# A change to a kernel

A Trainium2 kernel in raw Bass. Each change is traced through the code before it is run; then its result is given, and at the end why.

## The inputs

From the reference program:

~~~python
kernel_name = 'mk_gps_d1_gnn_r8_c06a70'
~~~

The reference program's inputs, by name, type and shape:

~~~text
x: float32 [6250, 512]
src: int32 [100000]
dst: int32 [100000]
L0_gnn_W_src: float32 [512, 512]
L0_gnn_b_src: float32 [512]
L0_gnn_W_dst: float32 [512, 512]
L0_gnn_b_dst: float32 [512]
L0_gnn_W_val: float32 [512, 512]
L0_gnn_b_val: float32 [512]
L0_gnn_attn_l: float32 [8, 64]
L0_gnn_attn_r: float32 [8, 64]
L0_mix_W_qkv: float32 [512, 1536]
L0_mix_random_matrix: float32 [64, 32]
L0_mix_W_out: float32 [512, 512]
L0_mix_b_out: float32 [512]
L0_ffn_Wr: float32 [512, 8]
L0_ffn_W1: float32 [8, 512, 256]
L0_ffn_W2: float32 [8, 256, 512]
~~~

## The kernel

This version passes the check below. Parts that the changes do not touch are left out, as marked.

~~~python
from contextlib import ExitStack
import numpy as np
import concourse.bass as bass
from concourse import mybir
F32 = mybir.dt.float32
I32 = mybir.dt.int32
U16 = mybir.dt.uint16
U32 = mybir.dt.uint32
BF16 = mybir.dt.bfloat16
ALU = mybir.AluOpType
ACT = mybir.ActivationFunctionType
AX = mybir.AxisListType
P = 128
N, D, E = 6250, 512, 100000
H, HF = 8, 64
HD = 32
X, XF = 8, 256
KC = D // P
NT = -(-N // P)
NP = NT * P
CH = 16
CJ = -(-E // (P * CH))
ET = CH * CJ
EP = ET * P
CL = CJ * P
ST = ET + NT - 1
BIG = 1.0e30
ROUND = 1.5 * 2.0 ** 23
NEG_SLOPE = 0.2
LN_EPS = 1e-5
U = 16
SETUP_DMAS, WEIGHT_DMAS, EXPERT_DMAS = 9, 8, 6
assert ST % U == 0 and NT % 2 == 1
SEMAPHORES = (
    "dst_scan_in", "dst_stepped", "el_idx", "el_in0", "el_in1", "el_kept", "el_stored", "ends_tp",
    "er_add", "er_hot", "er_hot_t", "er_mm", "er_split", "er_tp", "ex_exp", "ex_g", "ex_gelu",
    "ex_hmm", "ex_hs", "ex_ht", "ex_htp", "ex_lg", "ex_nmax", "ex_out", "ex_st0", "ex_st1", "ex_tp",
    "ex_x0", "ex_x1", "ex_xn", "ex_xt", "ex_ymm", "experts_in", "fin_st0", "fin_st1", "fold_mm",
    "fold_out", "fold_v", "g_in", "g_mm", "g_out", "ident_ready", "jn_1", "jn_2", "jn_3", "jn_a0",
# ... lines 40 to 42 left out
    "pj_kmin", "pj_kv", "pj_kva", "pj_mv", "pj_mvs", "pj_q", "pj_qexp", "pj_qf", "pj_qmin",
    "pj_st0", "pj_st1", "pj_tp", "pj_v", "pj_vout", "pj_x0", "pj_x1", "pj_xn", "pj_xt", "r_zeroed",
    "row_back", "row_in", "row_v", "sc_mm", "sc_out", "sc_tp", "sc_x0", "sc_x1", "sc_xn", "sc_xt",
    "scan_done", "scan_ends", "scan_v", "setup_in", "sm", "sm_diff", "src_stepped", "st_agg",
    "st_kept", "st_rstd", "st_seen", "st_sqrt", "st_var", "st_x0", "st_x1", "step_idx", "step_mm",
    "step_pv", "tab_begun", "tab_d", "tab_k", "tab_mm", "tab_ready", "tile_out", "tile_sum",
    "tp_el", "tp_el_out", "tp_m", "tp_m_out", "v_set", "weights_in")
def turns(eng, body, n=NT, u=2):
    for j in range(u):
        body(j, j, 0)
    with eng.Fori(1, n // u) as i:
        for j in range(u):
            body(i * u + j, j, i)
    for t in range(n // u * u, n):
        body(t, t % u, t // u)
def wait_past(eng, sem, t, lag):
    if not isinstance(t, int) or t >= lag:
        eng.wait_ge(sem, t + (1 - lag))
def later(t, lag):
    return not isinstance(t, int) or t >= lag
def gps_layer(nc, x, src_cols, dst_cols, dst_rows, w_src, b_src, w_dst, b_dst, w_val, b_val, attn_l,
              attn_r, w_qk_t, w_v, r_mat, w_out, b_out, w_r, w_1, w_2, out):
    el_table = nc.dram_tensor("el_table", (NP, H), F32, kind="Internal").ap()
    v_table = nc.dram_tensor("v_table", (NP, D), F32, kind="Internal").ap()
    x_mix = nc.dram_tensor("x_mix", (NP, D), F32, kind="Internal").ap()
    agg = nc.dram_tensor("agg", (NP, D + H), F32, kind="Internal").ap()
    x_mid = nc.dram_tensor("x_mid", (NP, D), F32, kind="Internal").ap()
    def rows(dram, t):
        return dram[bass.ds(t * P, P), :]
    with ExitStack() as ctx:
        def sb(name, shape, dt=F32):
            return ctx.enter_context(nc.sbuf_tensor(name, shape, dt))
        def sem(name):
            return ctx.enter_context(nc.semaphore(name))
        ident = sb("ident", [P, P])
        ident_b = sb("ident_b", [P, P], BF16)
        col_no = sb("col_no", [P, P])
        ones = sb("ones", [P, P])
        zeros = sb("zeros", [1, D])
        src_of = sb("src_of", [P, ET], I32)
        dst_of = sb("dst_of", [P, ET], I32)
        dst_f = sb("dst_f", [P, ET])
        dst_local = sb("dst_local", [P, ST])
        src_step = sb("src_step", [P, ST], I32)
        el_er = sb("el_er", [P, NT, 2 * H])
        er_parts = sb("er_parts", [P, NT, 3, H], BF16)
        er_rest = sb("er_rest", [P, NT, H])
        k_tab = sb("k_tab", [1, ST], U16)
        d_tab = sb("d_tab", [1, ST], U16)
# ... lines 92 to 95 left out
        small = sb("small", [P, 64])
        ARENA = 41400
        arena = sb("arena", [P, ARENA])
        def at(off, *shape, dt=None):
            n = int(np.prod(shape))
            assert off + n <= ARENA, (off, shape)
            v = arena[:, off:off + n]
            if dt is not None:
                v = v.bitcast(dt)
            if len(shape) == 2:
                v = v.rearrange("p (a b) -> p a b", a=shape[0])
            elif len(shape) == 3:
                v = v.rearrange("p (a b c) -> p a b c", a=shape[0], b=shape[1])
            return v
# ... lines 110 to 140 left out
        s_w = at(0, KC, D)
# ... lines 142 to 149 left out
        s_d = at(13200, ST)
        s_io = at(14200, ST)
        s_last = at(15200, ET)
        d128 = sb("d128", [P, ST])
        qn = [kf.rearrange("p (c t) -> p c t", c=2), ex[:, 1, :].rearrange("p (c t) -> p c t", c=2)]
        o = 0
        vg = at(o, U, D); o += U * D
        pv = at(o, 2, D + H); o += 2 * (D + H)
        hot = at(o, 2, P); o += 2 * P
        fin = at(o, 2, D + H); o += 2 * (D + H)
        assert o <= 2 * CL
        o = 0
# ... lines 162 to 170 left out
        ht = at(o, 2, D); o += 2 * D
        dy = at(o, 2, D); o += 2 * D
        assert o <= ARENA
        hot_b = sb("hot_b", [P, 2, P], BF16)
        hot_t = sb("hot_t", [P, 2, P], BF16)
        idx = sb("idx", [P, U], I32)
        idx_el = sb("idx_el", [P, 2, CH], I32)
        got_el = sb("got_el", [P, 2, CH, H])
        thr = sb("thr", [P, 1])
# ... lines 180 to 200 left out
        er_flat = er_parts[:].rearrange("p t i h -> p (t i h)")
        e_er_flat = e_er.rearrange("p k h -> p (k h)")
        e_el_flat = e_el.rearrange("p k h -> p (k h)")
        bank = [ctx.enter_context(nc.psum_tensor(f"bank{i}", [P, D], F32)) for i in range(7)]
        bank_b = ctx.enter_context(nc.psum_tensor("bank_b", [P, 2 * D], BF16))
        sems = {}
        def s(name):
            if name not in sems:
                sems[name] = sem(name)
            return sems[name]
# ... lines 211 to 214 left out
        def apart(eng, sem_, value):
            if not isinstance(value, int):
                value = eng.to_reg(value)
                eng.wait_ge(s("p_set"), 1)
            eng.wait_ge(sem_, value)
        def by_chunk(w):
            return w.rearrange("(c p) n -> p c n", p=P)
        def bcast(row_ap):
            return row_ap.broadcast_to([P, row_ap.shape[-1]])
        @block.sync
        def _(sp):
            for dst, src in ((src_of[:], src_cols), (dst_of[:], dst_cols), (s_w, by_chunk(w_src)),
                             (s_w2, by_chunk(w_dst)), (s_al, bcast(attn_l)), (s_ar, bcast(attn_r)),
                             (s_bs, bcast(b_src)), (s_bd, bcast(b_dst)),
                             (s_last[0:NT - 1, :].bitcast(I32), dst_cols[P - 1:P, :].broadcast_to([NT - 1, ET]))):
                sp.dma_start(dst, src).then_inc(s("setup_in"), 16)
            def stats(t, slot, r):
                wait_past(sp, s("st_seen"), t, 2)
                sp.dma_start(xs[:, slot, :], rows(x, t)).then_inc(s(f"st_x{slot}"), 16)
            turns(sp, stats)
            sp.wait_ge(s("r_zeroed"), 1)
            for dst, src in ((r_diag[0:HF, 0:HD], r_mat), (r_diag[HF:P, HD:2 * HD], r_mat),
                             (s_wqt, by_chunk(w_qk_t)), (wv, by_chunk(w_val)), (wmv, by_chunk(w_v)),
                             (wo, by_chunk(w_out)), (bv_all, bcast(b_val)), (bo_all, bcast(b_out))):
                sp.dma_start(dst, src).then_inc(s("weights_in"), 16)
            sp.wait_ge(s("st_seen"), NT)
            def scores(t, slot, r):
                wait_past(sp, s("sc_xn"), t, 2)
                sp.dma_start(xs[:, slot, :], rows(x, t)).then_inc(s(f"sc_x{slot}"), 16)
# ... lines 244 to 246 left out
            def proj(t, slot, r):
                wait_past(sp, s("pj_xn"), t, 2)
                sp.dma_start(xs[:, slot, :], rows(x, t)).then_inc(s(f"pj_x{slot}"), 16)
                if later(t, 1):
                    sp.wait_ge(s("pj_vout"), t)
                    sp.dma_start(rows(v_table, t - 1), vs[:, 1 - slot, :]).then_inc(s(f"pj_st{1 - slot}"), 16)
# ... lines 253 to 256 left out
            def mix(t, slot, r):
                wait_past(sp, s("mx_xb"), t, 2)
                sp.dma_start(xs[:, slot, :], rows(x, t)).then_inc(s(f"mx_x{slot}"), 16)
                if later(t, 1):
                    sp.wait_ge(s("mx_out"), t)
                    sp.dma_start(rows(x_mix, t - 1), vs[:, 1 - slot, :]).then_inc(s(f"mx_st{1 - slot}"), 16)
# ... lines 263 to 279 left out
            def join(t, slot, r):
                wait_past(sp, s("jn_x"), t, 2)
                sp.dma_start(da[:, slot, :], rows(agg, t)).then_inc(s(f"jn_a{slot}"), 16)
                sp.dma_start(db[:, slot, :], rows(x_mix, t)).then_inc(s(f"jn_b{slot}"), 16)
                if later(t, 1):
                    sp.wait_ge(s("jn_x"), t)
                    sp.dma_start(rows(x_mid, t - 1), dx[:, 1 - slot, :]).then_inc(s(f"jn_st{1 - slot}"), 16)
# ... lines 287 to 292 left out
            def moe(t, slot, r):
                wait_past(sp, s("ex_out"), t, 2)
                sp.dma_start(dx[:, slot, :], rows(x_mid, t)).then_inc(s(f"ex_x{slot}"), 16)
                if later(t, 1):
                    sp.wait_ge(s("ex_out"), t)
                    sp.dma_start(rows(out, t - 1), dy[:, 1 - slot, :]).then_inc(s(f"ex_st{1 - slot}"), 16)
# ... lines 299 to 304 left out
        def _(pool):
            kw = dict(allow_small_or_imprecise_dtypes=True)
            pool.memset(ident[:], 0.0).then_inc(s("p_set"), 1)
            pool.memset(ones[:], 1.0).then_inc(s("p_set"), 1)
            pool.memset(zeros[:], 0.0).then_inc(s("p_set"), 1)
            pool.wait_ge(s("p_set"), 1)
            pool.affine_select(out=ident[:], in_=ident[:], compare_op=ALU.not_equal, fill=1.0, base=0,
                               pattern=[[-1, P]], channel_multiplier=1).then_inc(s("p_set"), 1)
            pool.iota(col_no[:], [[1, P]], base=0, channel_multiplier=0, **kw).then_inc(s("p_set"), 1)
            pool.iota(thr[:], [[0, 1]], base=P, channel_multiplier=P, **kw).then_inc(s("p_set"), 1)
            pool.iota(s_io, [[1, ST]], base=0, channel_multiplier=0, **kw).then_inc(s("p_set"), 1)
            pool.iota(real_row[:], [[P, NT]], base=0, channel_multiplier=1, **kw).then_inc(s("p_row"), 1)
            pool.wait_ge(s("p_row"), 1)
            pool.tensor_scalar(real_row[:], real_row[:], float(N), None, ALU.is_lt).then_inc(s("p_set"), 1)
            pool.memset(r_diag, 0.0).then_inc(s("r_zeroed"), 1)
            pool.memset(kvt_diag, 0.0).then_inc(s("p_set"), 1)
            pool.memset(ks_diag, 0.0).then_inc(s("p_set"), 1)
            pool.memset(at_acc, 0.0).then_inc(s("p_set"), 1)
            pool.wait_ge(s("setup_in"), SETUP_DMAS * 16)
            pool.wait_ge(s("el_stored"), 16)
            def keep(t, slot, r):
                pool.wait_ge(s(f"el_in{slot}"), (r + 1) * (16 * CH))
                pool.tensor_copy(e_el_flat[:, bass.ds(t * P, P)], got_el[:, slot].rearrange("p c h -> p (c h)"))\
                    .then_inc(s("el_kept"), 1)
            def gather(t, slot, r):
                wait_past(pool, s("el_kept"), t, 2)
                pool.tensor_copy(idx_el[:, slot, :], src_of[:, bass.ds(t * CH, CH)])\
                    .then_inc(s("el_idx"), 1)
                apart(pool, s("el_idx"), t + 1)
                for c in range(CH):
                    pool.indirect_dma_start(got_el[:, slot, c, :], None, el_table,
                                            bass.IndirectOffsetOnAxis(ap=idx_el[:, slot, c:c + 1], axis=0))\
                        .then_inc(s(f"el_in{slot}"), 16)
                if later(t, 1):
                    keep(t - 1, 1 - slot, (r - 1 if slot == 0 else r))
            turns(pool, gather, CJ)
            keep(CJ - 1, (CJ - 1) % 2, (CJ - 1) // 2)
            for name, n in (("pj_st0", NT // 2 + 1), ("pj_st1", NT // 2), ("mx_st0", NT // 2 + 1), ("mx_st1", NT // 2)):
                pool.wait_ge(s(name), 16 * n)
            pool.wait_ge(s("src_stepped"), ST)
            pool.wait_ge(s("p_ready"), 1)
            def values(t, j, r):
                if j % 8 == 0:
                    wait_past(pool, s("step_pv"), t, 9)
                    pool.tensor_copy(idx[:, j:j + 8], src_step[:, bass.ds(t, 8)]).then_inc(s("step_idx"), 1)
                    apart(pool, s("step_idx"), r * (U // 8) + (j // 8 + 1))
                if later(t, U):
                    apart(pool, s("step_pv"), t + (1 - U))
                pool.indirect_dma_start(vg[:, j, :], None, v_table,
                                        bass.IndirectOffsetOnAxis(ap=idx[:, j:j + 1], axis=0))\
                    .then_inc(gathered[j], 16)
            turns(pool, values, ST, U)
        @block.scalar
        def _(act):
            act.wait_ge(s("fold_mm"), KC)
            for c in range(KC):
                act.activation(wqk[:, c, :], bank[c][:], ACT.Copy).then_inc(s("fold_out"), 1)
            act.wait_ge(s("st_var"), 1)
            act.activation(rstd[:], rstd[:], ACT.Sqrt).then_inc(s("st_sqrt"), 1)
            def scores(t, slot, r):
                act.wait_ge(s("sc_tp"), t + 1)
                wait_past(act, s("sc_mm"), t, 2)
                act.activation(xt[:, slot, :], bank[slot][:], ACT.Copy).then_inc(s("sc_xt"), 1)
            turns(act, scores)
            act.wait_ge(s("sc_mm"), NT)
            def proj(t, slot, r):
                act.wait_ge(s("pj_tp"), t + 1)
                wait_past(act, s("pj_q"), t, 2)
                act.activation(xt[:, slot, :], bank[slot][:], ACT.Copy).then_inc(s("pj_xt"), 1)
                act.wait_ge(s("pj_mv"), t + 1)
                act.activation(mv, bank[3][:], ACT.Copy).then_inc(s("pj_mvs"), 1)
                act.wait_ge(s("pj_kmin"), t + 1)
                act.activation(ex[:, 0, :], ex[:, 0, :], ACT.Exp).then_inc(s("pj_kexp"), 1)
                act.wait_ge(s("pj_qmin"), t + 1)
                act.activation(ex[:, 1, :], ex[:, 1, :], ACT.Exp).then_inc(s("pj_qexp"), 1)
            turns(act, proj)
            act.wait_ge(s("g_mm"), 1)
            for c in range(2):
                act.activation(g_mat[:, c, :], bank[c][:], ACT.Copy).then_inc(s("g_out"), 1)
            def expand(t, slot, r):
                k = act.value_load(k_tab[0:1, bass.ds(t, 1)], min_val=0, max_val=ET - 1)
                act.activation(src_step[:, bass.ds(t, 1)], src_of[:, bass.ds(k, 1)], ACT.Copy).then_inc(s("src_stepped"), 1)
                act.wait_ge(s("er_tp"), t + 1)
                wait_past(act, s("er_mm"), t, 2)
                act.activation(hot_t[:, slot, :], bank_b[:, slot * D:slot * D + P], ACT.Copy).then_inc(s("er_hot_t"), 1)
            turns(act, expand, ST)
            for g in range(-(-CJ // 4)):
                n = min(4, CJ - 4 * g)
                act.wait_ge(s("tp_el"), g + 1)
                act.activation(t_el[:, g * D:g * D + n * P], bank[g % 4][:, 0:n * P], ACT.Copy).then_inc(s("tp_el_out"), 1)
            m_flat = e_m.rearrange("p k h -> p (k h)")
            for g in range(-(-CJ // 4)):
                n = min(4, CJ - 4 * g)
                act.wait_ge(s("tp_m"), g + 1)
                act.activation(m_flat[:, 4 * g * P:(4 * g + n) * P], bank[g % 4][:, 0:n * P], ACT.Copy).then_inc(s("tp_m_out"), 1)
            act.wait_ge(s("sm_diff"), 1)
            act.activation(e_el, e_el, ACT.Exp).then_inc(s("p_ready"), 1)
            def finish(t, slot, r):
                act.wait_ge(s("tile_sum"), t + 1)
                if later(t, 2):
                    act.wait_ge(s(f"fin_st{slot}"), r * 16)
                act.activation(fin[:, slot, 0:D], bank[0][:], ACT.Copy)
                act.activation(fin[:, slot, D:D + H], bank[1][:, 0:H], ACT.Copy).then_inc(s("tile_out"), 1)
                act.wait_ge(s("tile_out"), t + 1)
                act.dma_start(rows(agg, t), fin[:, slot, :]).then_inc(s(f"fin_st{slot}"), 16)
# ... lines 410 to 412 left out
            def moe(t, slot, r):
                act.wait_ge(s("ex_tp"), t + 1)
                if later(t, 2):
                    act.wait_ge(s("ex_hmm"), 4 * t - 4)
                act.activation(dt_[:, slot, :], bank[slot][:], ACT.Copy).then_inc(s("ex_xt"), 1)
                act.wait_ge(s("ex_nmax"), t + 1)
                act.activation(pr[:], lg[:], ACT.Exp, bias=nmax[:], accum_out=psum_[:]).then_inc(s("ex_exp"), 1)
                for q in range(4):
                    act.wait_ge(s("ex_hmm"), 4 * t + (q + 1))
                    if q >= 2 or later(t, 1):
                        act.wait_ge(s("ex_htp"), 4 * t + (q - 1))
                    act.activation(hs[:, q % 2, :], bank[2 + q % 2][:], ACT.Gelu).then_inc(s("ex_gelu"), 1)
            turns(act, moe)
        @block.vector
        def _(dve):
            dve.wait_ge(s("p_set"), 11)
            dve.tensor_copy(ident_b[:], ident[:]).then_inc(s("ident_ready"), 1)
            dve.memset(mean_var[:], 0.0).then_inc(s("v_set"), 1)
            dve.wait_ge(s("setup_in"), SETUP_DMAS * 16)
            dve.tensor_copy(dst_f[:], dst_of[:]).then_inc(s("v_set"), 1)
            R_ = NT - 1
            dve.tensor_copy(s_last[0:R_, :], s_last[0:R_, :].bitcast(I32)).then_inc(s("v_set"), 1)
            dve.wait_ge(s("v_set"), 3)
            dve.tensor_scalar(s_d[0:R_, 0:ET], s_last[0:R_, :], thr[0:R_, :], None, ALU.is_lt).then_inc(s("v_set"), 1)
            dve.wait_ge(s("v_set"), 4)
            dve.tensor_reduce(small[0:R_, 0:1], s_d[0:R_, 0:ET], AX.X, ALU.add).then_inc(s("v_set"), 1)
            dve.wait_ge(s("v_set"), 5)
            dve.scalar_tensor_tensor(small[0:R_, 1:2], thr[0:R_, :], 1.0 / P, small[0:R_, 0:1], ALU.mult, ALU.add)\
                .then_inc(s("v_set"), 1)
            dve.wait_ge(s("v_set"), 6)
            dve.tensor_scalar(s_cnt[0:R_, :], s_io[0:R_, :], small[0:R_, 1:2], None, ALU.is_ge).then_inc(s("tab_begun"), 1)
            n = 0
            for w, a, b, lo in ((s_w, s_al, s_bs, 0), (s_w2, s_ar, s_bd, H)):
# ... lines 446 to 483 left out
            def stats(t, slot, r):
                dve.wait_ge(s(f"st_x{slot}"), (r + 1) * 16)
                wait_past(dve, s("st_agg"), t, 1)
                dve.bn_stats(bn[:], xs[:, slot, :]).then_inc(s("st_seen"), 1)
                wait_past(dve, s("st_kept"), t, 1)
                apart(dve, s("st_seen"), t + 1)
                dve.bn_aggr(ag[:], bn[:]).then_inc(s("st_agg"), 1)
                dve.wait_ge(s("st_agg"), t + 1)
                dve.tensor_copy(mv_flat[:, bass.ds(t * 2, 2)], ag[:]).then_inc(s("st_kept"), 1)
# ... lines 493 to 498 left out
            def normed(out_, in_, t):
                return dve.tensor_scalar(out_, in_, mv_flat[:, bass.ds(t * 2, 1)], rstd[:, bass.ds(t, 1)],
                                         ALU.subtract, ALU.mult)
            def score_out(t, slot):
                dve.wait_ge(s("sc_mm"), t + 1)
                dve.tensor_tensor(el_er_flat[:, bass.ds(t * 2 * H, 2 * H)], bank[2 + slot][:, 0:2 * H], blr, ALU.add).then_inc(s("sc_out"), 1)
            def scores(t, slot, r):
                dve.wait_ge(s(f"sc_x{slot}"), (r + 1) * 16)
                wait_past(dve, s("sc_tp"), t, 1)
                normed(xn, xs[:, slot, :], t).then_inc(s("sc_xn"), 1)
                if later(t, 1):
                    score_out(t - 1, 1 - slot)
# ... lines 511 to 515 left out
                dve.tensor_copy(er_parts[:, :, i, :], rest).then_inc(s("er_split"), 1)
                dve.wait_ge(s("er_split"), 2 * i + 1)
                if i < 2:
                    dve.tensor_tensor(er_rest[:], rest, er_parts[:, :, i, :], ALU.subtract).then_inc(s("er_split"), 1)
                    dve.wait_ge(s("er_split"), 2 * i + 2)
            dve.wait_ge(s("weights_in"), WEIGHT_DMAS * 16)
            def kv_add(t):
                dve.wait_ge(s("pj_kv"), t + 1)
                wait_past(dve, s("pj_kva"), t, 1)
                dve.tensor_tensor(at_acc, at_acc, bank[6][:, 0:KC * HF + 2], ALU.add).then_inc(s("pj_kva"), 1)
# ... lines 526 to 567 left out
            def mix(t, slot, r):
# ... lines 569 to 575 left out
                dve.wait_ge(s("mx_norm"), t + 1)
                dve.tensor_scalar(ex[:, 0, :], bank[slot][:, 0:2 * P], 1e-6, None, ALU.add).then_inc(s("mx_n1"), 1)
                dve.wait_ge(s("mx_n1"), t + 1)
                dve.reciprocal(ex[:, 0, :], ex[:, 0, :]).then_inc(s("mx_n2"), 1)
# ... lines 580 to 585 left out
                dve.tensor_tensor(vs[:, slot, :], vs[:, slot, :], bank[2 + slot][:], ALU.add).then_inc(s("mx_out"), 1)
            turns(dve, mix)
            dve.memset(e_er, 0.0).then_inc(s("er_add"), 1)
            def er_add(t, slot):
                k = dve.value_load(k_tab[0:1, bass.ds(t, 1)], min_val=0, max_val=ET - 1)
                dve.wait_ge(s("er_mm"), t + 1)
                dve.wait_ge(s("er_add"), t + 1)
                dve.tensor_tensor(e_er_flat[:, bass.ds(k * H, H)], e_er_flat[:, bass.ds(k * H, H)], bank[slot][:, 0:H],
                                  ALU.add).then_inc(s("er_add"), 1)
            def expand(t, slot, r):
                k = dve.value_load(k_tab[0:1, bass.ds(t, 1)], min_val=0, max_val=ET - 1)
                dve.tensor_tensor(dst_local[:, bass.ds(t, 1)], dst_f[:, bass.ds(k, 1)], d128[:, bass.ds(t, 1)],
                                  ALU.subtract).then_inc(s("dst_stepped"), 1)
                dve.wait_ge(s("dst_stepped"), t + 1)
                wait_past(dve, s("er_tp"), t, 2)
                dve.tensor_scalar(hot_b[:, slot, :], col_no[:], dst_local[:, bass.ds(t, 1)], None, ALU.is_equal)\
                    .then_inc(s("er_hot"), 1)
                if later(t, 1):
                    er_add(t - 1, 1 - slot)
            turns(dve, expand, ST)
            er_add(ST - 1, (ST - 1) % 2)
            dve.wait_ge(s("dst_scan_in"), 16 * CH)
            dve.tensor_tensor(t_pen[:, 1:CL], dst_scan[:, 1:CL], dst_scan[:, 0:CL - 1], ALU.not_equal).then_inc(s("scan_v"), 1)
            dve.tensor_copy(edge_first[:, 0:1], dst_scan[:, 0:1])
            dve.tensor_copy(edge_first[:, 1:2], dst_scan[:, CL - 1:CL])
            dve.memset(t_pen[:, 0:1], 0.0)
            dve.memset(t_pen[:, CL:CL + 1], 0.0).then_inc(s("scan_v"), 1)
            dve.wait_ge(s("scan_v"), 2)
            dve.tensor_scalar(t_pen[:, 1:CL], t_pen[:, 1:CL], -BIG, None, ALU.mult).then_inc(s("scan_v"), 1)
            dve.wait_ge(s("scan_v"), 3)
            dve.wait_ge(s("tp_el_out"), -(-CJ // 4))
            dve.tensor_tensor_scan(t_run, t_pen[:, 0:CL], t_el, -BIG, ALU.add, ALU.max).then_inc(s("scan_v"), 1)
            dve.wait_ge(s("scan_v"), 4)
            dve.tensor_copy(edge_first[:, 2:3], t_run[:, CL - 1:CL]).then_inc(s("scan_ends"), 1)
            def R(i):
                return row[0:1, i, :]
            FIRST, LAST, RUN, CONN, WHOLE, PEN_IN, PEN_W, OUT_, IN_, PEN_INB, PEN_WB = range(11)
            hc = lambda a: a.rearrange("o (h c) -> o h c", c=CH)
            n = 0
            def link(ins):
                nonlocal n
                n += 1
                ins.then_inc(s("row_v"), 1)
                dve.wait_ge(s("row_v"), n)
# ... lines 630 to 647 left out
            dve.tensor_copy(col[:, 0:1], bank[6][:, 0:1]).then_inc(s("scan_v"), 1)
            dve.wait_ge(s("scan_v"), 5)
            dve.tensor_tensor_scan(t_run, t_pen[:, 0:CL], t_el, col[:, 0:1], ALU.add, ALU.max).then_inc(s("scan_v"), 1)
# ... lines 651 to 654 left out
            dve.tensor_copy(edge_first[:, 3:4], t_el[:, 0:1]).then_inc(s("scan_ends"), 1)
# ... lines 656 to 662 left out
            dve.tensor_copy(col[:, 1:2], bank[6][:, 0:1]).then_inc(s("scan_v"), 1)
            dve.wait_ge(s("scan_v"), 8)
            dve.tensor_tensor_scan(t_el[:, ::-1], t_pen[:, 1:CL + 1][:, ::-1], t_run[:, ::-1], col[:, 1:2], ALU.add, ALU.max)\
                .then_inc(s("scan_done"), 1)
            dve.wait_ge(s("er_add"), ST + 1)
            dve.wait_ge(s("el_kept"), CJ)
            dve.tensor_tensor(e_el, e_el, e_er, ALU.add).then_inc(s("sm"), 1)
            dve.wait_ge(s("sm"), 1)
            dve.scalar_tensor_tensor(e_el, e_el, NEG_SLOPE, e_el, ALU.mult, ALU.max).then_inc(s("sm"), 1)
            dve.wait_ge(s("tp_m_out"), -(-CJ // 4))
            dve.tensor_tensor(e_m, e_m, e_er, ALU.add).then_inc(s("sm"), 1)
            dve.wait_ge(s("sm"), 3)
            dve.scalar_tensor_tensor(e_m, e_m, NEG_SLOPE, e_m, ALU.mult, ALU.max).then_inc(s("sm"), 1)
            dve.wait_ge(s("sm"), 4)
            dve.tensor_tensor(e_el, e_el, e_m, ALU.subtract).then_inc(s("sm_diff"), 1)
            dve.wait_ge(s("p_ready"), 1)
            def step(t, j, r):
                k = dve.value_load(k_tab[0:1, bass.ds(t, 1)], min_val=0, max_val=ET - 1)
                b = j % 2
                wait_past(dve, s("step_mm"), t, 2)
                dve.tensor_scalar(hot[:, b, :], col_no[:], dst_local[:, bass.ds(t, 1)], None, ALU.is_equal)
                dve.tensor_copy(pv[:, b, D:D + H], e_el_flat[:, bass.ds(k * H, H)])
                dve.wait_ge(gathered[j], (r + 1) * 16)
                dve.tensor_tensor(pv[:, b, 0:D].rearrange("p (h f) -> p h f", h=H),
                                  vg[:, j, :].rearrange("p (h f) -> p h f", h=H),
                                  e_el_flat[:, bass.ds(k * H, H)].unsqueeze(2).broadcast_to([P, H, HF]),
                                  ALU.mult).then_inc(s("step_pv"), 1)
            turns(dve, step, ST, U)
            def join(t, slot, r):
# ... lines 692 to 696 left out
                dve.tensor_tensor(dn.rearrange("p (h f) -> p h f", h=H), da[:, slot, 0:D].rearrange("p (h f) -> p h f", h=H),
                                  den[:].unsqueeze(2).broadcast_to([P, H, HF]), ALU.mult).then_inc(s("jn_3"), 1)
                dve.wait_ge(s("jn_3"), t + 1)
                dve.wait_ge(s(f"jn_b{slot}"), (r + 1) * 16)
# ... lines 701 to 720 left out
                def link(ins):
                    nonlocal n
                    n += 1
                    ins.then_inc(s("ex_g"), 1)
                    apart(dve, s("ex_g"), t * 10 + n)
# ... lines 726 to 754 left out
        def _(pe):
            def product(dst, pairs, opened=True, closed=True):
                n = len(pairs)
                for i, (a, b) in enumerate(pairs):
                    last = pe.matmul(dst, a, b, start=(opened and i == 0), stop=(closed and i == n - 1))
                return last
            def transposed(dst, src, n=KC):
                for c in range(n):
                    last = pe.transpose(dst[:, c * P:(c + 1) * P], src[:, c * P:(c + 1) * P], ident[:])
                return last
# ... lines 765 to 776 left out
            def scores(t, slot, r):
                pe.wait_ge(s("sc_xn"), t + 1)
                wait_past(pe, s("sc_xt"), t, 2)
                transposed(bank[slot], xn).then_inc(s("sc_tp"), 1)
                pe.wait_ge(s("sc_xt"), t + 1)
                wait_past(pe, s("sc_out"), t, 2)
                product(bank[2 + slot][:, 0:2 * H], [(xt[:, slot, c * P:(c + 1) * P], wlr[:, c, :]) for c in range(KC)])\
                    .then_inc(s("sc_mm"), 1)
            turns(pe, scores)
            pe.wait_ge(s("sc_out"), NT)
            def chunks(slot):
                return [xt[:, slot, c * P:(c + 1) * P] for c in range(KC)]
            def kv(t):
                pe.wait_ge(s("pj_mvs"), t + 1)
                pe.wait_ge(s("pj_kf"), t + 1)
                wait_past(pe, s("pj_kva"), t, 1)
                for j in range(KC):
                    product(bank[6][:, j * HF:(j + 1) * HF], [(mv[:, j * P:(j + 1) * P], kf[:, j * HF:(j + 1) * HF])])
                for c in range(2):
                    last = product(bank[6][:, KC * HF + c:KC * HF + c + 1],
                                   [(kf[:, c * P:(c + 1) * P], real_row[:, bass.ds(t, 1)])])
                last.then_inc(s("pj_kv"), 1)
            def turn_over(t, slot):
                pe.wait_ge(s("pj_xn"), t + 1)
                wait_past(pe, s("pj_xt"), t, 2)
                transposed(bank[slot], xn).then_inc(s("pj_tp"), 1)
# ... lines 803 to 825 left out
            for c in range(2):
                last = product(bank[c][:], [(kvt_diag[:, j, :], wo[:, j, :]) for j in (2 * c, 2 * c + 1)])
            last.then_inc(s("g_mm"), 1)
            pe.wait_ge(s("g_out"), 2)
            def mix(t, slot, r):
                wait_past(pe, s("mx_n1"), t, 2)
                for c in range(2):
                    last = product(bank[slot][:, c * P:(c + 1) * P], [(ks_diag[:, c, :], q_feat[:, c, bass.ds(t * P, P)])])
                last.then_inc(s("mx_norm"), 1)
                pe.wait_ge(s("mx_qn"), t + 1)
                wait_past(pe, s("mx_out"), t, 2)
                product(bank[2 + slot][:], [(qn[slot][:, c, :], g_mat[:, c, :]) for c in range(2)]).then_inc(s("mx_mm"), 1)
            turns(pe, mix)
            def turn_hot(t, slot):
                pe.wait_ge(s("er_hot"), t + 1)
                wait_past(pe, s("er_hot_t"), t, 2)
                pe.transpose(bank_b[:, slot * D:slot * D + P], hot_b[:, slot, :], ident_b[:]).then_inc(s("er_tp"), 1)
            def expand(t, slot, r):
                d = pe.value_load(d_tab[0:1, bass.ds(t, 1)], min_val=0, max_val=NT - 1)
                turn_hot(t, slot)
                pe.wait_ge(s("er_hot_t"), t + 1)
                if later(t, 2):
                    pe.wait_ge(s("er_add"), t)
                product(bank[slot][:, 0:H], [(hot_t[:, slot, :], er_flat[:, bass.ds(d * 3 * H + i * H, H)])
                                             for i in range(3)]).then_inc(s("er_mm"), 1)
            pe.wait_ge(s("mx_out"), NT)
            turns(pe, expand, ST)
            pe.wait_ge(s("er_add"), ST + 1)
            pe.wait_ge(s("el_kept"), CJ)
            for g in range(-(-CJ // 4)):
                if g >= 4:
                    pe.wait_ge(s("tp_el_out"), g - 3)
                for i in range(min(4, CJ - 4 * g)):
                    last = pe.transpose(bank[g % 4][:, i * P:(i + 1) * P], e_el_flat[:, (4 * g + i) * P:(4 * g + i + 1) * P], ident[:])
                last.then_inc(s("tp_el"), 1)
            pe.wait_ge(s("scan_ends"), 1)
            for i in range(3):
                last = pe.transpose(bank[5][0:1, i * P:(i + 1) * P], edge_first[:, i:i + 1], ident[:])
            last.then_inc(s("ends_tp"), 1)
            in_row = row[0:1, 11, :]
            pe.wait_ge(s("row_in"), 1)
            product(bank[6][:, 0:1], [(in_row, ones[0:1, 0:1])]).then_inc(s("row_back"), 1)
            pe.wait_ge(s("scan_ends"), 2)
            pe.transpose(bank[5][0:1, 0:P], edge_first[:, 3:4], ident[:]).then_inc(s("ends_tp"), 1)
# ... lines 870 to 873 left out
            for g in range(-(-CJ // 4)):
                if g >= 4:
                    pe.wait_ge(s("tp_m_out"), g - 3)
                for i in range(min(4, CJ - 4 * g)):
                    last = pe.transpose(bank[g % 4][:, i * P:(i + 1) * P], t_el[:, (4 * g + i) * P:(4 * g + i + 1) * P], ident[:])
                last.then_inc(s("tp_m"), 1)
            pe.wait_ge(s("tp_m_out"), -(-CJ // 4))
            def empty(opened, closed):
                pe.matmul(bank[0][:], zeros[0:1, 0:P], zeros[0:1, :], start=opened, stop=closed)
                return pe.matmul(bank[1][:, 0:H], zeros[0:1, 0:P], zeros[0:1, 0:H], start=opened, stop=closed)
            def step(t, j, r):
                turn = pe.value_load(turn_tab[0:1, bass.ds(t, 1)], min_val=0, max_val=NT)
                pe.wait_ge(s("step_pv"), t + 1)
                pe.matmul(bank[0][:], hot[:, j % 2, :], pv[:, j % 2, 0:D], start=False, stop=False)
                pe.matmul(bank[1][:, 0:H], hot[:, j % 2, :], pv[:, j % 2, D:D + H], start=False, stop=False)\
                    .then_inc(s("step_mm"), 1)
                with pe.If(turn):
                    empty(False, True).then_inc(s("tile_sum"), 1)
                    pe.wait_ge(s("tile_out"), turn)
                    empty(True, False)
# ... lines 894 to 906 left out
                def hidden(q):
                    if q >= 2 or later(t, 1):
                        pe.wait_ge(s("ex_gelu"), 4 * t + (q - 1))
                    product(bank[2 + q % 2][:], [(a, w1[:, c, q * D:(q + 1) * D]) for c, a in enumerate(xc)])\
                        .then_inc(s("ex_hmm"), 1)
                def turned(q):
                    pe.wait_ge(s("ex_hs"), 4 * t + (q + 1))
                    if q >= 1 or later(t, 1):
                        pe.wait_ge(s("ex_ht"), 4 * t + q)
                    transposed(bank[4], hs[:, q % 2, :]).then_inc(s("ex_htp"), 1)
                def summed(q):
                    pe.wait_ge(s("ex_ht"), 4 * t + (q + 1))
                    if q == 0:
                        wait_past(pe, s("ex_out"), t, 1)
                    product(bank[5][:], [(ht[:, q % 2, c * P:(c + 1) * P], w2[:, 4 * q + c, :]) for c in range(KC)],
                            opened=(q == 0), closed=(q == 3)).then_inc(s("ex_ymm"), 1)
# ... lines 923 to 932 left out
_OUT = (NP, D)
def kernel(**inputs):
# ... lines 935 to 938 left out
    def padded(a, n):
        b = _np.zeros((n,) + a.shape[1:], a.dtype)
        b[:a.shape[0]] = a
        return b
    a = {k: _np.ascontiguousarray(v) for k, v in inputs.items()}
    def columns(edges):
        return edges.reshape(CH, CJ, P).transpose(2, 1, 0).reshape(P, ET)
    src = padded(a["src"], EP)
    dst = _np.full((EP,), 2 * NP, a["dst"].dtype)
# ... lines 948 to 963 left out
    for name, v in laid.items():
        v = _np.ascontiguousarray(v)
        arrays[f"in_{name}"] = v
        args[name] = nc.dram_tensor(f"in_{name}", v.shape, _mybir.dt.from_np(v.dtype), kind="ExternalInput").ap()
    args["out"] = nc.dram_tensor("out_0", _OUT, _mybir.dt.float32, kind="ExternalOutput").ap()
# ... lines 969 to 972 left out
~~~

## The check

Each version is built for the chip and then run in the instruction-level simulator with its race detector on. The run must end, and the outputs must be finite and agree with the reference within bounds. A version can fail by a data race, a semaphore race, a deadlock, NaN or inf, wrong values, a read of memory that it has not written, or a refusal by the build. The simulator fills memory that was never written with NaN and refuses most reads of bytes that still belong to an earlier tile.

## Change 1, to the kernel above

~~~diff
--- before.py
+++ after.py
@@ -29,11 +29,13 @@
 NEG_SLOPE = 0.2
 LN_EPS = 1e-5
 U = 16
+G = 4
+SG = ST // G
 SETUP_DMAS, WEIGHT_DMAS, EXPERT_DMAS = 9, 8, 6
-assert ST % U == 0 and NT % 2 == 1
+assert ST % U == 0 and SG % 2 == 0 and U % G == 0 and NT % 2 == 1
 SEMAPHORES = (
     "dst_scan_in", "dst_stepped", "el_idx", "el_in0", "el_in1", "el_kept", "el_stored", "ends_tp",
-    "er_add", "er_hot", "er_hot_t", "er_mm", "er_split", "er_tp", "ex_exp", "ex_g", "ex_gelu",
+    "er_add", "er_hot", "er_hot_t", "er_mm", "er_got", "er_split", "er_tp", "ex_exp", "ex_g", "ex_gelu",
     "ex_hmm", "ex_hs", "ex_ht", "ex_htp", "ex_lg", "ex_nmax", "ex_out", "ex_st0", "ex_st1", "ex_tp",
     "ex_x0", "ex_x1", "ex_xn", "ex_xt", "ex_ymm", "experts_in", "fin_st0", "fin_st1", "fold_mm",
     "fold_out", "fold_v", "g_in", "g_mm", "g_out", "ident_ready", "jn_1", "jn_2", "jn_3", "jn_a0",
@@ -43,7 +45,7 @@
     "pj_kmin", "pj_kv", "pj_kva", "pj_mv", "pj_mvs", "pj_q", "pj_qexp", "pj_qf", "pj_qmin",
     "pj_st0", "pj_st1", "pj_tp", "pj_v", "pj_vout", "pj_x0", "pj_x1", "pj_xn", "pj_xt", "r_zeroed",
     "row_back", "row_in", "row_v", "sc_mm", "sc_out", "sc_tp", "sc_x0", "sc_x1", "sc_xn", "sc_xt",
-    "scan_done", "scan_ends", "scan_v", "setup_in", "sm", "sm_diff", "src_stepped", "st_agg",
+    "scan_done", "scan_ends", "scan_v", "setup_in", "sm", "sm_diff", "ends_stepped", "st_agg",
     "st_kept", "st_rstd", "st_seen", "st_sqrt", "st_var", "st_x0", "st_x1", "step_idx", "step_mm",
     "step_pv", "tab_begun", "tab_d", "tab_k", "tab_mm", "tab_ready", "tile_out", "tile_sum",
     "tp_el", "tp_el_out", "tp_m", "tp_m_out", "v_set", "weights_in")
@@ -78,12 +80,10 @@
         ident_b = sb("ident_b", [P, P], BF16)
         col_no = sb("col_no", [P, P])
         ones = sb("ones", [P, P])
-        zeros = sb("zeros", [1, D])
-        src_of = sb("src_of", [P, ET], I32)
-        dst_of = sb("dst_of", [P, ET], I32)
-        dst_f = sb("dst_f", [P, ET])
+        zeros = sb("zeros", [1, D], BF16)
+        ends_of = sb("ends_of", [P, 2, ET], I32)
+        ends_step = sb("ends_step", [P, 2, ST], I32)
         dst_local = sb("dst_local", [P, ST])
-        src_step = sb("src_step", [P, ST], I32)
         el_er = sb("el_er", [P, NT, 2 * H])
         er_parts = sb("er_parts", [P, NT, 3, H], BF16)
         er_rest = sb("er_rest", [P, NT, H])
@@ -154,8 +154,8 @@
         qn = [kf.rearrange("p (c t) -> p c t", c=2), ex[:, 1, :].rearrange("p (c t) -> p c t", c=2)]
         o = 0
         vg = at(o, U, D); o += U * D
-        pv = at(o, 2, D + H); o += 2 * (D + H)
-        hot = at(o, 2, P); o += 2 * P
+        pv = at(o, G, D + H); o += G * (D + H)
+        hot = at(o, 2, G, P); o += 2 * G * P
         fin = at(o, 2, D + H); o += 2 * (D + H)
         assert o <= 2 * CL
         o = 0
@@ -171,8 +171,9 @@
         ht = at(o, 2, D); o += 2 * D
         dy = at(o, 2, D); o += 2 * D
         assert o <= ARENA
-        hot_b = sb("hot_b", [P, 2, P], BF16)
-        hot_t = sb("hot_t", [P, 2, P], BF16)
+        hot_b = sb("hot_b", [P, 2, G, P], BF16)
+        hot_t = sb("hot_t", [P, 2, G * P], BF16)
+        er_got = sb("er_got", [P, G, H])
         idx = sb("idx", [P, U], I32)
         idx_el = sb("idx_el", [P, 2, CH], I32)
         got_el = sb("got_el", [P, 2, CH, H])
@@ -203,6 +204,7 @@
         e_el_flat = e_el.rearrange("p k h -> p (k h)")
         bank = [ctx.enter_context(nc.psum_tensor(f"bank{i}", [P, D], F32)) for i in range(7)]
         bank_b = ctx.enter_context(nc.psum_tensor("bank_b", [P, 2 * D], BF16))
+        turned_hot = [bank_b, bank[6][:].bitcast(BF16)]
         sems = {}
         def s(name):
             if name not in sems:
@@ -223,7 +225,7 @@
             return row_ap.broadcast_to([P, row_ap.shape[-1]])
         @block.sync
         def _(sp):
-            for dst, src in ((src_of[:], src_cols), (dst_of[:], dst_cols), (s_w, by_chunk(w_src)),
+            for dst, src in ((ends_of[:, 0, :], src_cols), (ends_of[:, 1, :], dst_cols), (s_w, by_chunk(w_src)),
                              (s_w2, by_chunk(w_dst)), (s_al, bcast(attn_l)), (s_ar, bcast(attn_r)),
                              (s_bs, bcast(b_src)), (s_bd, bcast(b_dst)),
                              (s_last[0:NT - 1, :].bitcast(I32), dst_cols[P - 1:P, :].broadcast_to([NT - 1, ET]))):
@@ -328,7 +330,7 @@
                     .then_inc(s("el_kept"), 1)
             def gather(t, slot, r):
                 wait_past(pool, s("el_kept"), t, 2)
-                pool.tensor_copy(idx_el[:, slot, :], src_of[:, bass.ds(t * CH, CH)])\
+                pool.tensor_copy(idx_el[:, slot, :], ends_of[:, 0, bass.ds(t * CH, CH)])\
                     .then_inc(s("el_idx"), 1)
                 apart(pool, s("el_idx"), t + 1)
                 for c in range(CH):
@@ -341,12 +343,12 @@
             keep(CJ - 1, (CJ - 1) % 2, (CJ - 1) // 2)
             for name, n in (("pj_st0", NT // 2 + 1), ("pj_st1", NT // 2), ("mx_st0", NT // 2 + 1), ("mx_st1", NT // 2)):
                 pool.wait_ge(s(name), 16 * n)
-            pool.wait_ge(s("src_stepped"), ST)
+            pool.wait_ge(s("ends_stepped"), SG)
             pool.wait_ge(s("p_ready"), 1)
             def values(t, j, r):
                 if j % 8 == 0:
                     wait_past(pool, s("step_pv"), t, 9)
-                    pool.tensor_copy(idx[:, j:j + 8], src_step[:, bass.ds(t, 8)]).then_inc(s("step_idx"), 1)
+                    pool.tensor_copy(idx[:, j:j + 8], ends_step[:, 0, bass.ds(t, 8)]).then_inc(s("step_idx"), 1)
                     apart(pool, s("step_idx"), r * (U // 8) + (j // 8 + 1))
                 if later(t, U):
                     apart(pool, s("step_pv"), t + (1 - U))
@@ -381,13 +383,20 @@
             act.wait_ge(s("g_mm"), 1)
             for c in range(2):
                 act.activation(g_mat[:, c, :], bank[c][:], ACT.Copy).then_inc(s("g_out"), 1)
-            def expand(t, slot, r):
-                k = act.value_load(k_tab[0:1, bass.ds(t, 1)], min_val=0, max_val=ET - 1)
-                act.activation(src_step[:, bass.ds(t, 1)], src_of[:, bass.ds(k, 1)], ACT.Copy).then_inc(s("src_stepped"), 1)
-                act.wait_ge(s("er_tp"), t + 1)
-                wait_past(act, s("er_mm"), t, 2)
-                act.activation(hot_t[:, slot, :], bank_b[:, slot * D:slot * D + P], ACT.Copy).then_inc(s("er_hot_t"), 1)
-            turns(act, expand, ST)
+            def keep_hot(g, slot):
+                act.wait_ge(s("er_tp"), g + 1)
+                wait_past(act, s("er_mm"), g, 2)
+                act.activation(hot_t[:, slot, :], turned_hot[slot][:, 0:G * P], ACT.Copy)\
+                    .then_inc(s("er_hot_t"), 1)
+            def expand(g, slot, r):
+                for i in range(G):
+                    k = act.value_load(k_tab[0:1, bass.ds(g * G + i, 1)], min_val=0, max_val=ET - 1)
+                    last = act.activation(ends_step[:, :, bass.ds(g * G + i, 1)], ends_of[:, :, bass.ds(k, 1)], ACT.Copy)
+                last.then_inc(s("ends_stepped"), 1)
+                if later(g, 1):
+                    keep_hot(g - 1, 1 - slot)
+            turns(act, expand, SG)
+            keep_hot(SG - 1, 1)
             for g in range(-(-CJ // 4)):
                 n = min(4, CJ - 4 * g)
                 act.wait_ge(s("tp_el"), g + 1)
@@ -429,17 +438,16 @@
             dve.tensor_copy(ident_b[:], ident[:]).then_inc(s("ident_ready"), 1)
             dve.memset(mean_var[:], 0.0).then_inc(s("v_set"), 1)
             dve.wait_ge(s("setup_in"), SETUP_DMAS * 16)
-            dve.tensor_copy(dst_f[:], dst_of[:]).then_inc(s("v_set"), 1)
             R_ = NT - 1
             dve.tensor_copy(s_last[0:R_, :], s_last[0:R_, :].bitcast(I32)).then_inc(s("v_set"), 1)
+            dve.wait_ge(s("v_set"), 2)
+            dve.tensor_scalar(s_d[0:R_, 0:ET], s_last[0:R_, :], thr[0:R_, :], None, ALU.is_lt).then_inc(s("v_set"), 1)
             dve.wait_ge(s("v_set"), 3)
-            dve.tensor_scalar(s_d[0:R_, 0:ET], s_last[0:R_, :], thr[0:R_, :], None, ALU.is_lt).then_inc(s("v_set"), 1)
+            dve.tensor_reduce(small[0:R_, 0:1], s_d[0:R_, 0:ET], AX.X, ALU.add).then_inc(s("v_set"), 1)
             dve.wait_ge(s("v_set"), 4)
-            dve.tensor_reduce(small[0:R_, 0:1], s_d[0:R_, 0:ET], AX.X, ALU.add).then_inc(s("v_set"), 1)
-            dve.wait_ge(s("v_set"), 5)
             dve.scalar_tensor_tensor(small[0:R_, 1:2], thr[0:R_, :], 1.0 / P, small[0:R_, 0:1], ALU.mult, ALU.add)\
                 .then_inc(s("v_set"), 1)
-            dve.wait_ge(s("v_set"), 6)
+            dve.wait_ge(s("v_set"), 5)
             dve.tensor_scalar(s_cnt[0:R_, :], s_io[0:R_, :], small[0:R_, 1:2], None, ALU.is_ge).then_inc(s("tab_begun"), 1)
             n = 0
             for w, a, b, lo in ((s_w, s_al, s_bs, 0), (s_w2, s_ar, s_bd, H)):
@@ -586,24 +594,31 @@
                 dve.tensor_tensor(vs[:, slot, :], vs[:, slot, :], bank[2 + slot][:], ALU.add).then_inc(s("mx_out"), 1)
             turns(dve, mix)
             dve.memset(e_er, 0.0).then_inc(s("er_add"), 1)
-            def er_add(t, slot):
-                k = dve.value_load(k_tab[0:1, bass.ds(t, 1)], min_val=0, max_val=ET - 1)
-                dve.wait_ge(s("er_mm"), t + 1)
-                dve.wait_ge(s("er_add"), t + 1)
-                dve.tensor_tensor(e_er_flat[:, bass.ds(k * H, H)], e_er_flat[:, bass.ds(k * H, H)], bank[slot][:, 0:H],
-                                  ALU.add).then_inc(s("er_add"), 1)
-            def expand(t, slot, r):
-                k = dve.value_load(k_tab[0:1, bass.ds(t, 1)], min_val=0, max_val=ET - 1)
-                dve.tensor_tensor(dst_local[:, bass.ds(t, 1)], dst_f[:, bass.ds(k, 1)], d128[:, bass.ds(t, 1)],
-                                  ALU.subtract).then_inc(s("dst_stepped"), 1)
-                dve.wait_ge(s("dst_stepped"), t + 1)
-                wait_past(dve, s("er_tp"), t, 2)
-                dve.tensor_scalar(hot_b[:, slot, :], col_no[:], dst_local[:, bass.ds(t, 1)], None, ALU.is_equal)\
+            def er_add(g, slot):
+                dve.wait_ge(s("er_mm"), g + 1)
+                wait_past(dve, s("er_add"), g * G, 0)
+                dve.tensor_reduce(er_got[:], bank[slot][:, 0:G * 3 * H].rearrange("p (g i h) -> p g h i", g=G, i=3),
+                                  AX.X, ALU.add).then_inc(s("er_got"), 1)
+                dve.wait_ge(s("er_got"), g + 1)
+                for i in range(G):
+                    k = dve.value_load(k_tab[0:1, bass.ds(g * G + i, 1)], min_val=0, max_val=ET - 1)
+                    dve.wait_ge(s("er_add"), g * G + (i + 1))
+                    dve.tensor_tensor(e_er_flat[:, bass.ds(k * H, H)], e_er_flat[:, bass.ds(k * H, H)], er_got[:, i, :],
+                                      ALU.add).then_inc(s("er_add"), 1)
+            def expand(g, slot, r):
+                dve.wait_ge(s("ends_stepped"), g + 1)
+                dve.tensor_tensor(dst_local[:, bass.ds(g * G, G)], ends_step[:, 1, bass.ds(g * G, G)],
+                                  d128[:, bass.ds(g * G, G)], ALU.subtract).then_inc(s("dst_stepped"), 1)
+                dve.wait_ge(s("dst_stepped"), g + 1)
+                wait_past(dve, s("er_tp"), g, 2)
+                dve.tensor_tensor(hot_b[:, slot], col_no[:].unsqueeze(1).broadcast_to([P, G, P]),
+                                  dst_local[:, bass.ds(g * G, G)].unsqueeze(2).broadcast_to([P, G, P]), ALU.is_equal)\
                     .then_inc(s("er_hot"), 1)
-                if later(t, 1):
-                    er_add(t - 1, 1 - slot)
-            turns(dve, expand, ST)
-            er_add(ST - 1, (ST - 1) % 2)
+                if later(g, 2):
+                    er_add(g - 2, slot)
+            turns(dve, expand, SG)
+            for g in (SG - 2, SG - 1):
+                er_add(g, g % 2)
             dve.wait_ge(s("dst_scan_in"), 16 * CH)
             dve.tensor_tensor(t_pen[:, 1:CL], dst_scan[:, 1:CL], dst_scan[:, 0:CL - 1], ALU.not_equal).then_inc(s("scan_v"), 1)
             dve.tensor_copy(edge_first[:, 0:1], dst_scan[:, 0:1])
@@ -677,10 +692,13 @@
             dve.tensor_tensor(e_el, e_el, e_m, ALU.subtract).then_inc(s("sm_diff"), 1)
             dve.wait_ge(s("p_ready"), 1)
             def step(t, j, r):
+                if j % G == 0:
+                    wait_past(dve, s("step_mm"), t, 2 * G - (G - 1))
+                    dve.tensor_tensor(hot[:, j // G % 2], col_no[:].unsqueeze(1).broadcast_to([P, G, P]),
+                                      dst_local[:, bass.ds(t, G)].unsqueeze(2).broadcast_to([P, G, P]), ALU.is_equal)
                 k = dve.value_load(k_tab[0:1, bass.ds(t, 1)], min_val=0, max_val=ET - 1)
-                b = j % 2
-                wait_past(dve, s("step_mm"), t, 2)
-                dve.tensor_scalar(hot[:, b, :], col_no[:], dst_local[:, bass.ds(t, 1)], None, ALU.is_equal)
+                b = j % G
+                wait_past(dve, s("step_mm"), t, G)
                 dve.tensor_copy(pv[:, b, D:D + H], e_el_flat[:, bass.ds(k * H, H)])
                 dve.wait_ge(gathered[j], (r + 1) * 16)
                 dve.tensor_tensor(pv[:, b, 0:D].rearrange("p (h f) -> p h f", h=H),
@@ -836,20 +854,25 @@
                 wait_past(pe, s("mx_out"), t, 2)
                 product(bank[2 + slot][:], [(qn[slot][:, c, :], g_mat[:, c, :]) for c in range(2)]).then_inc(s("mx_mm"), 1)
             turns(pe, mix)
-            def turn_hot(t, slot):
-                pe.wait_ge(s("er_hot"), t + 1)
-                wait_past(pe, s("er_hot_t"), t, 2)
-                pe.transpose(bank_b[:, slot * D:slot * D + P], hot_b[:, slot, :], ident_b[:]).then_inc(s("er_tp"), 1)
-            def expand(t, slot, r):
-                d = pe.value_load(d_tab[0:1, bass.ds(t, 1)], min_val=0, max_val=NT - 1)
-                turn_hot(t, slot)
-                pe.wait_ge(s("er_hot_t"), t + 1)
-                if later(t, 2):
-                    pe.wait_ge(s("er_add"), t)
-                product(bank[slot][:, 0:H], [(hot_t[:, slot, :], er_flat[:, bass.ds(d * 3 * H + i * H, H)])
-                                             for i in range(3)]).then_inc(s("er_mm"), 1)
+            def er_of(g, slot):
+                pe.wait_ge(s("er_hot_t"), g + 1)
+                wait_past(pe, s("er_got"), g, 2)
+                for i in range(G):
+                    d = pe.value_load(d_tab[0:1, bass.ds(g * G + i, 1)], min_val=0, max_val=NT - 1)
+                    last = product(bank[slot][:, i * 3 * H:(i + 1) * 3 * H],
+                                   [(hot_t[:, slot, i * P:(i + 1) * P], er_flat[:, bass.ds(d * 3 * H, 3 * H)])])
+                last.then_inc(s("er_mm"), 1)
+            def expand(g, slot, r):
+                pe.wait_ge(s("er_hot"), g + 1)
+                wait_past(pe, s("er_hot_t"), g, 2)
+                for i in range(G):
+                    last = pe.transpose(turned_hot[slot][:, i * P:(i + 1) * P], hot_b[:, slot, i, :], ident_b[:])
+                last.then_inc(s("er_tp"), 1)
+                if later(g, 1):
+                    er_of(g - 1, 1 - slot)
             pe.wait_ge(s("mx_out"), NT)
-            turns(pe, expand, ST)
+            turns(pe, expand, SG)
+            er_of(SG - 1, 1)
             pe.wait_ge(s("er_add"), ST + 1)
             pe.wait_ge(s("el_kept"), CJ)
             for g in range(-(-CJ // 4)):
@@ -884,8 +907,8 @@
             def step(t, j, r):
                 turn = pe.value_load(turn_tab[0:1, bass.ds(t, 1)], min_val=0, max_val=NT)
                 pe.wait_ge(s("step_pv"), t + 1)
-                pe.matmul(bank[0][:], hot[:, j % 2, :], pv[:, j % 2, 0:D], start=False, stop=False)
-                pe.matmul(bank[1][:, 0:H], hot[:, j % 2, :], pv[:, j % 2, D:D + H], start=False, stop=False)\
+                pe.matmul(bank[0][:], hot[:, j // G % 2, j % G, :], pv[:, j % G, 0:D], start=False, stop=False)
+                pe.matmul(bank[1][:, 0:H], hot[:, j // G % 2, j % G, :], pv[:, j % G, D:D + H], start=False, stop=False)\
                     .then_inc(s("step_mm"), 1)
                 with pe.If(turn):
                     empty(False, True).then_inc(s("tile_sum"), 1)
~~~

### Trace

1. The diff, hunk by hunk.
- Constants: `G = 4`, `SG = ST // G`, new assert. Semaphores: `er_got` added, `ends_stepped` replaces `src_stepped`.
- SBUF: `zeros` becomes BF16. `ends_of`/`ends_step` replace `src_of`, `dst_of`, `dst_f`, `src_step`. `hot_b` and `hot_t` grow by G, and `er_got` is new.
- Arena: `pv` gets G slots, `hot` 2 x G, and `fin` moves up.
- PSUM: `turned_hot` is `bank_b` and bank 6 viewed as BF16.
- SP and Pool: renamed sources, and a wait for SG instead of ST.
- ACT: `expand` copies both edge ends; `keep_hot` lags one group.
- DVE: `v_set` renumbered, grouped `er_add`/`expand`, grouped `hot` in `step`.
- PE: grouped transposes, `er_of`, new `hot`/`pv` indices.

2. Constants. NT = 49, CJ = 49 and ET = 784, so ST = 784 + 48 = 832 and SG = 208. 832 % 16 = 0, 208 is even, 16 % 4 = 0 and 49 is odd, so the assert holds. `turns` with u = 2 leaves no remainder.

3. `v_set`. The increments are mean_var memset 1, `s_last` copy 2, `is_lt` 3, reduce 4, and `scalar_tensor_tensor` 5. The waits 2, 3, 4, 5 stand before the matching readers. The removed `dst_f` copy had only `expand` as a printed reader. Lines 446 to 483 are left out and the diff does not touch them.

4. Who writes `ends_step` before it is read? ACT writes columns g*4..g*4+3 of both planes, and the fourth copy increments `ends_stepped`. ACT starts and finishes in strict FIFO, as the Trainium skill's tensor page has it for ACT queues, and an increment on the producing instruction fires at its completion. DVE waits `ends_stepped` >= g+1 before reading plane 1. Pool waits for 208, which covers all 832 columns. Both planes of `ends_of` are loaded under `setup_in`, as their separate predecessors were. Values reach 2*NP = 12544, below 2^24, so the fp32 datapath keeps them exact.

5. Is `tensor_tensor` with int32 `ends_step`, fp32 `d128` and fp32 output legal? The vector page says integer operands are converted to FP32 internally. The result is an exact small integer. Nothing printed refuses mixed inputs.

6. `hot_b` and the transposed tiles.
- DVE at g waits `er_tp` >= g-1, so the transposes of g-2 have read the slot. At g = 2 that is 1, and at g = 207 it is 206.
- PE waits `er_hot_t` >= g-1 before refilling `turned_hot[slot]`, so `keep_hot(g-2)` has read it.
- `keep_hot(g)` waits `er_mm` >= g-1, so the matmuls of g-2 have read `hot_t[slot]`.
- Each transpose block is 128 bf16 = 256 bytes; four take 1024 bytes of a 2 KiB bank. Runs are even and 4-byte aligned, which the PSUM page asks of a 2-byte transpose.

7. Is bank 6 free in this phase? Its earlier printed users are `kv` and `kv_add`. PE enters the phase after `mx_out` >= NT, and DVE issues that after its projection work. The printed `mix` uses banks 0 to 3. The next use, `row_back`, follows `er_add` >= ST+1 on PE, hence every ACT read. While PE writes one slot ACT reads the other, in a different bank.

8. `er_of`. One matmul per edge column gives 24 fp32 outputs at offset 24*i; four fill 96 columns. Each has start and stop set, so a later start clears bits that no pending sum needs. `er_parts` is laid out [NT, 3, H], so `d*3*H` with length 3*H takes all three parts of one tile. The reduce over `p g h i` adds exactly those parts. Bank reuse: `er_of(g)` waits `er_got` >= g-1, and reduce g-2 is then complete.

9. `er_got` on DVE. The reduce at g waits `er_add` >= 4g+1 (memset plus 4g adds), so earlier reads have finished. The adds wait `er_got` >= g+1, then `er_add` >= 4g+i+1, keeping repeated k ordered. The first trip needs 1, from the memset; the last add brings the count to 833 = ST+1, as PE expects. The operand has three free dimensions and only one PSUM input.

10. Can the three engines lock? ACT 0 steps, DVE 0 raises `er_hot` 1, PE 0 raises `er_tp` 1. ACT 1 steps, then keeps 0. DVE 1 raises `er_hot` 2; PE 1 transposes, then multiplies 0. ACT 2 steps; DVE 2 raises `er_hot` 3, then adds 0 at `er_mm` >= 1. PE 2 transposes and multiplies 1; DVE 3 adds 1. In the middle, DVE g needs ACT g, which needs only `keep_hot(g-2)`, which needs `er_tp` g-1 and `er_mm` g-3. All of these are earlier. The tails `keep_hot(207)`, `er_of(207)`, `er_add(206)` and `er_add(207)` finish the counts. No cycle appears.

11. `hot` in `step`. At j % 4 = 0 the lag is 5, so the wait is `step_mm` >= t-4. At t = 8 that is 4: steps 0 to 3, the former users of half 0, are done. At t = 16 it is 12, covering steps 8 to 11. At t = 828 it is 824. Half j // 4 % 2 agrees on both engines across trips, since U = 16.

12. `pv` in `step`. The lag 4 means `step_mm` >= t-3, so step t-4 has read the slot. `hot` has no increment of its own. It precedes `step_pv` on the strict FIFO DVE, and an output hazard keeps later ops from overtaking it; PE waits `step_pv` >= t+1. No DVE instruction reads `hot`.

13. Arena. vg 8192, pv 4*520 = 2080, hot 1024, fin 1040: 12336 in all, against 2*CL = 12544. The assert holds. The region beyond the old 10528 is newly used. Its writers come after `p_ready`, which follows `sm_diff`, the last printed use of scan data. Lines 110 to 140 and 162 to 170 are left out.

14. `zeros` in BF16. `empty` uses it for both operands, so the pair matches; it adds or writes zeros in banks 0 and 1. The memset is still counted in `p_set`.

15. SBUF growth in bytes: -9408 - 3328 - 1024 + 6272 + 6656 + 3072 + 128 = +2368. Printed buffers come to about 204100 of roughly 212992; `turn_tab` and other hidden tiles are not sized on the page. The total cannot be formed.

16. Weighing. No printed race, deadlock, value error or illegal operand was found. The riskiest new access is the transpose into bank 6 as BF16, closed by `pe.wait_ge(s("mx_out"), NT)` at entry and `wait_past(pe, s("er_hot_t"), g, 2)` inside. The residual risk is SBUF room and the mixed-dtype subtract. The forecast is a pass.

Verdict before the run: it passes the check (chance of passing: 84 in 100).

### Result

The version passed the check.

## Why change 1 passed

A near version failed with a data race:

~~~text
PsumBankConflict: PSUM bank conflict (core 0): PE WRITE(bank_b) and the earlier Activation READ(bank_b) both use PSUM bank 7, partitions 0-31, and nothing orders them: the earlier instruction is Activation instruction #261 and engine PE is only synchronized with Activation instructions through #260.
Prior Instruction I-1129 : ACT Activation wait:S[er_tp]>=1 out=[dt.bfloat16@hot_t_set:[[1024, 128], [1, 512]]] in=[dt.bfloat16@bank_b_set:[[1024, 128], [1, 512]], 0, 1, 0] func=ActivationFunctionType.Copy  update:S[er_hot_t]++1
[cut]
~~~

From that version to this one:

~~~diff
--- before.py
+++ after.py
@@ -205,4 +205,5 @@
         bank = [ctx.enter_context(nc.psum_tensor(f"bank{i}", [P, D], F32)) for i in range(7)]
         bank_b = ctx.enter_context(nc.psum_tensor("bank_b", [P, 2 * D], BF16))
+        turned_hot = [bank_b, bank[6][:].bitcast(BF16)]
         sems = {}
         def s(name):
@@ -386,5 +387,5 @@
                 act.wait_ge(s("er_tp"), g + 1)
                 wait_past(act, s("er_mm"), g, 2)
-                act.activation(hot_t[:, slot, :], bank_b[:, slot * D:slot * D + G * P], ACT.Copy)\
+                act.activation(hot_t[:, slot, :], turned_hot[slot][:, 0:G * P], ACT.Copy)\
                     .then_inc(s("er_hot_t"), 1)
             def expand(g, slot, r):
@@ -866,5 +867,5 @@
                 wait_past(pe, s("er_hot_t"), g, 2)
                 for i in range(G):
-                    last = pe.transpose(bank_b[:, slot * D + i * P:slot * D + (i + 1) * P], hot_b[:, slot, i, :], ident_b[:])
+                    last = pe.transpose(turned_hot[slot][:, i * P:(i + 1) * P], hot_b[:, slot, i, :], ident_b[:])
                 last.then_inc(s("er_tp"), 1)
                 if later(g, 1):
~~~

The easiest place to break was the PSUM bank that PE fills while ACT empties the other slot. `bank_b` is `[P, 2 * D]` in BF16, which is 2048 bytes: one whole bank, both slots included.

PE now transposes group g before `er_of(g - 1, 1 - slot)`. Its guard against ACT is `wait_past(pe, s("er_hot_t"), g, 2)`, which means `er_hot_t` >= g-1. That proves `keep_hot(g-2)` finished, not `keep_hot(g-1)`. At g = 1 there is no wait on `er_hot_t` at all.

The near version kept both slots in `bank_b`. Its message shows ACT #261, with `wait:S[er_tp]>=1` and an `er_hot_t` increment, which is `keep_hot(0)`. PE was synchronized only through #260. The PE write is likely group 1's transpose; the message does not print it.

The rule comes from the message and the PSUM page: two engines on one bank and quadrant need an order, even at disjoint columns. `turned_hot = [bank_b, bank[6][:].bitcast(BF16)]` puts the slots in two banks, so the lag of two groups is enough.

The passing kernel before the change shared one bank safely. PE waited `pe.wait_ge(s("er_hot_t"), t + 1)` before its products, hence before transposing t+1.

On a chip. No chip run of this version is shown, and a pass in the simulator leaves that open.

The trace in hindsight. The forecast was right. Step 7 decided it: "While PE writes one slot ACT reads the other, in a different bank."

Step 16 is true of bank 6: the two waits it names order each transpose there after the earlier uses of that bank. They are enough only because the other slot lies in a different bank; the near version keeps the inner wait with both slots in `bank_b` and fails.

Step 12 rests on an unsupported reason in "an output hazard keeps later ops from overtaking it". The Trainium skill's VectorE page says an op that is not held starts earlier, and that DRAIN is no data-visibility fence.

The pass settles, for the build and simulator, steps 5 and 15 (mixed dtypes, SBUF room). Steps 3, 13 and 15 touched left-out lines.

To carry over. When a software pipeline lets PE write one slot while ACT still reads the other, check that the two slots do not share a PSUM bank and quadrant, because a wait lagging two turns does not order the write after the newest read of the other slot.
